# A change to a kernel

A Trainium2 kernel in raw Bass. Each change is traced through the code before it is run; then its result is given, and at the end why.

## The inputs

From the reference program:

~~~python
kernel_name = 'mk_recurrent_d2_jaxref_r8_cf61c7'
~~~

The reference program's inputs, by name, type and shape:

~~~text
L0_attn_x: float32 [1, 1024, 512]
L0_attn_Wqk_w: float32 [128, 512]
L0_attn_Wqk_b: float32 [128]
L0_attn_Wv_w: float32 [64, 512]
L0_attn_Wv_b: float32 [64]
L0_attn_Wo_w: float32 [512, 64]
L0_attn_Wo_b: float32 [512]
L0_ffn_W_base: float32 [512, 512]
L0_ffn_b_base: float32 [512]
L0_ffn_W_router: float32 [8, 512]
L0_ffn_A: float32 [8, 16, 512]
L0_ffn_B: float32 [8, 512, 16]
L1_attn_Wq: float32 [4096, 512]
L1_attn_Wk: float32 [1024, 512]
L1_attn_Wv: float32 [1024, 512]
L1_attn_Wo: float32 [512, 4096]
L1_attn_q_norm_w: float32 [128]
L1_attn_k_norm_w: float32 [128]
L1_ffn_w_up_codes: int32 [704512]
L1_ffn_w_up_absmax: float32 [11008]
L1_ffn_b_up: float32 [1376]
L1_ffn_w_up_lora_a: float32 [512, 16]
L1_ffn_w_up_lora_b: float32 [16, 1376]
L1_ffn_w_down_codes: int32 [704512]
L1_ffn_w_down_absmax: float32 [11008]
L1_ffn_b_down: float32 [512]
L1_ffn_w_down_lora_a: float32 [1376, 16]
L1_ffn_w_down_lora_b: float32 [16, 512]
~~~

## The kernel

This version passes the check below. Parts that the changes do not touch are left out, as marked.

~~~python
import math
import numpy as np
import concourse.bass as bass
from concourse import mybir
from contextlib import ExitStack
F32 = mybir.dt.float32
F32R = mybir.dt.float32r
I32 = mybir.dt.int32
ALU = mybir.AluOpType
ACT = mybir.ActivationFunctionType
AX = mybir.AxisListType
P = 128
TOK, D = 1024, 512
NT, KT = TOK // P, D // P
H0, E0 = 8, 8
NEXP, RANK0 = 8, 16
HKV, GRP, HD = 8, 4, 128
FF, RANK1 = 1376, 16
FT = -(-FF // P)
# ... lines 20 to 28 left out
UNITS, HEADS = 4, 4
NBX = UNITS * NT
W_H, W_L = 0, 5120
WOUT = KT * 768
QT = 10240
KTR = 12288
VN = 14336
PT = 16384
# ... lines 37 to 48 left out
C_BUP = C_QKW + 2
C_SLOPE = C_BUP + FT
C_ISL = C_SLOPE + HKV * GRP
C_EXP = C_ISL + HKV * 5
NCONST = C_EXP + 9
# ... lines 54 to 73 left out
QK_FIRST = ((0, 0), (2, 0), (2, 1))
QK_THEN = ((1, 0), (3, 0), (3, 1), (0, 1), (1, 1))
T_A = {}
for _x in ([("QK",) + x for x in QK_FIRST] + [("VAR", t) for t in range(NT)] + [("QK",) + x for x in QK_THEN]):
    T_A[_x] = NT + len(T_A)
# ... lines 79 to 85 stand in the diff
_b = [("B", 0, m) for m in range(3 * KT)]
FILL = {0: _b[BASE_PRE:10], 1: _b[10:] + [("HN", 0)], 11: [("XB", 0)]}
for _t in range(1, NT):
    _b, _x = [("B", _t, m) for m in range(3 * KT)], 3 * _t - (1 if _t < EARLY else 0)
    FILL.update({_x: _b[:5], _x + 1: _b[5:10], _x + 2: _b[10:] + [("HN", _t)]})
# ... lines 91 to 108 left out
def token_items(s, first, last):
    return [(kind, s - d) for d, kind in enumerate(("OS", "OH", "WO", "LS", "LA", "XT")) if first <= s - d < last]
def head_items(s):
    return token_items(s, 0, EARLY) if s >= 0 else []
def unit_items(x):
    fill = FILL.get(x, []) + head_items(x - EARLY_X)
    first, second, extra = couples(x) if x <= 23 else (None, None, None)
    seq = [("ST", 0)] + ([first] if first else []) + ([("PV", x - 1)] if x else [])
    seq += fill[:2] + [("ST", 1)] + ([second] if second else []) + fill[2:] + ([extra] if extra else [])
    return seq + ([("SH", x // NT + 1)] if x in (7, 15, 23) else [])
M_AT = {("SH", 0): 0}
# ... lines 120 to 122 left out
        M_AT[_i] = _k
# ... lines 124 to 128 left out
STEPS = NT * HKV
# ... lines 130 to 132 left out
def block_of(n):
    return ORDER[n % NT]
def slot_items(n):
    j = n % NT
    nk = block_of(n) + 1
    s1, s2, kv = n + 1 < STEPS, n + 2 < STEPS, n + NT < STEPS
    seq = []
# ... lines 140 to 176 left out
    else:
# ... lines 178 to 195 left out
        put("WO")
# ... lines 197 to 200 left out
        weights("Q", 2, 3)
        keys(5, 6, 7)
    put("QK", when=s2)
    ffn(STEPS - 2, ("FH", 0))
    ffn(STEPS - 1, ("FH", 1), "UP")
    put("E", "DB")
    ffn(STEPS - 2, ("FL", 0))
# ... lines 208 to 232 stand in the diff
S_BASE = S_PRO + 4
W_BASE = len(W_AT)
PV_BASE = UNITS * NT
OT_BASE = 0
EX_PRO = 0
EX_BASE = EX_PRO + 4
C_PRO = {("K", 0, 0): 0, ("K", 0, 1): 1, ("Q", 0, 0): 2, ("Q", 0, 1): 3, ("Q", 0, 2): 4, ("Q", 0, 3): 5,
         ("K", 1, 0): 6, ("K", 1, 1): 7}
def _tables():
    t, s, w, pv = T_BASE, S_BASE, W_BASE, PV_BASE
    c = len(C_PRO)
    sq = 8
    at = {}
# ... lines 246 to 277 left out
AT, T_LAST, S_END, W_END, PV_END, NCHUNK = _tables()
# ... lines 279 to 287 left out
def at(g, i, name):
    if isinstance(g, int):
        return AT[LOOP * g + i, name]
    step = AT[LOOP + i, name] - AT[i, name] if i >= 0 else AT[2 * LOOP + i, name] - AT[LOOP + i, name]
    return g * step + AT[i, name]
# ... lines 293 to 298 left out
def hold(eng, sem, value, passed):
    eng.wait_ge(sem, value)
    if not isinstance(value, int):
        eng.sem_inc(passed, 1)
class Tally:
    def __init__(self, eng, sem, passed):
        self.eng, self.sem, self.passed, self.base, self.n = eng, sem, passed, 0, 0
    def done(self, ins):
        ins.then_inc(self.sem, 1)
        self.n += 1
    def settle(self):
        hold(self.eng, self.sem, self.base + self.n, self.passed)
    def link(self, ins):
        self.done(ins)
        self.settle()
# ... lines 314 to 316 left out
def program(nc, x, w0, w1, codes, absmax, lora, consts, rows, rel, out):
    with ExitStack() as ctx:
        def sb(name, shape, dt=F32):
            return ctx.enter_context(nc.sbuf_tensor(name, shape, dt))
        def sem(name):
            return ctx.enter_context(nc.semaphore(name))
        x1_dram = nc.dram_tensor("x1_scratch", (TOK, D), F32, kind="Internal").ap()
        wd_dram = nc.dram_tensor("dequantised", (P, FT * 1024), F32, kind="Internal").ap()
        XT = sb("XT", [P, 2, KT, TOK], F32R)
# ... lines 326 to 331 left out
        REL = sb("REL", [P, TOK])
        RAW = sb("RAW", [P, 2, RAWC])
        QN = sb("QN", [P, 5 * HD])
        VS = sb("VS", [P, 4, HD])
        DQ = sb("DQ", [P, 4, DQN])
        C = sb("C", [P, NCONST])
        JUNK = sb("JUNK", [P, 10, HD], mybir.dt.bfloat16)
        NM = sb("NM", [P, 8])
        SM = sb("SM", [P, 8])
        RI = sb("RI", [P, 8])
        SQ = sb("SQ", [P, 2, 5])
        SQB = sb("SQB", [P, 2, 5])
        SQC = sb("SQC", [P, 2, 5])
        INV = sb("INV", [P, 2, 5])
        SLC = sb("SLC", [P, 4])
        QKW = sb("QKW", [P, 2])
        ST = sb("ST", [P, 2, 6])
# ... lines 349 to 354 stand in the diff
        MS = sb("MS", [P, 5])
        BQ = sb("BQ", [P, 4])
        RS = sb("RS", [P, 2, 8])
        ON = sb("ON", [P, 2, P])
        LA = DQ[:, :, :].rearrange("p a n -> p (a n)")
        HN = LA[:, 0:1024]
        ROWS = LA[:, 1536:1536 + NROWS]
# ... lines 362 to 364 left out
        XS = [PBF[:, t * D:(t + 1) * D] for t in range(4)]
        XN = [PBF[:, (4 + t) * D:(5 + t) * D] for t in range(4)]
        TMP = [PBF[:, (8 + t) * D:(9 + t) * D] for t in range(4)]
        PT0 = [PBF[:, k * HEADS * D:(k + 1) * HEADS * D] for k in range(2)]
        VF = K2F[:, 0:2048].rearrange("p (b h e) -> p b h e", b=NT, h=H0)
        X1 = [REL[:, 0:D], REL[:, D:2 * D], QN[:, 0:D], VS[:, :, :].rearrange("p a n -> p (a n)")] + XS
        X1N = [TMP[2], TMP[3], TMP[2], TMP[3]] + XN
        KN = [QN[:, 4 * HD:5 * HD]] + [K2F[:, 3072 + k * P:3200 + k * P] for k in range(3)]
# ... lines 373 to 379 left out
        S = [ctx.enter_context(nc.psum_tensor(f"S{k}", [P, 1024], F32)) for k in range(2)]
        T = [ctx.enter_context(nc.psum_tensor(f"T{k}", [P, 512], F32)) for k in range(2)]
        VB = ctx.enter_context(nc.psum_tensor("VB", [P, 512], F32))
        WB = ctx.enter_context(nc.psum_tensor("WB", [P, 512], F32))
# ... lines 384 to 395 left out
        t_full = sem("t_full")
        t_act = sem("t_act")
        t_free = sem("t_free")
        m_full = sem("m_full")
        m_free = sem("m_free")
        s_full = sem("s_full")
        s_free = sem("s_free")
        w_full = sem("w_full")
        w_free = sem("w_free")
        pv_done = sem("pv_done")
# ... lines 406 to 421 left out
        st_exp = sem("st_exp")
        sums_ready = sem("sums_ready")
        on_ready = sem("on_ready")
        vf_clear = sem("vf_clear")
        exp_done = sem("exp_done")
        probs_ready = sem("probs_ready")
        w_high = sem("w_high")
        split = sem("split")
        v_split = sem("v_split")
        squares0 = sem("squares0")
        k0_inv = sem("k0_inv")
        k0_ready = sem("k0_ready")
        squares = sem("squares")
        inv_ready = sem("inv_ready")
        qk_ready = sem("qk_ready")
        var_ready = sem("var_ready")
        rstd_ready = sem("rstd_ready")
# ... lines 439 to 444 stand in the diff
        row_exp = sem("row_exp")
        y_ready = sem("y_ready")
        y_tanh = sem("y_tanh")
        gate_done = sem("gate_done")
# ... lines 449 to 472 left out
        def kv(group, off, n):
            return R[:, KTR + off:KTR + off + n] if group % 2 == 0 else K2[:, off:off + n]
        def kvf(group, off, n):
            return kv(group, off, n).bitcast(F32)
        def w1_view(kind, k, base):
            a, n = w1_place(kind, k)
            if kind != "K":
                return r(base + a, n)
            return r(base + k * 1536, 1536).rearrange("p (k n) -> p k n", k=2)[:, :, 512:768]
        def raw_view(kind, q):
            v = RAW[:, q % 2, 0:512]
            return v.rearrange("p (k n) -> p k n", k=2) if kind == "K" else v
        def y_psum(u):
            if u in (4, 5):
# ... lines 487 to 492 stand in the diff
            return tile((FW_HI, FW_LO)[half][j])[:, kt * P:(kt + 1) * P]
        def down_weights(half, j):
            return tile((FW_HI, FW_LO)[half][j])[:, 512:1024]
        def delta_bank(j, down):
            return VB if down and j >= 2 else WB
        def r(off, n, p=P):
            return R[0:p, off:off + n]
# ... lines 500 to 502 left out
        def _(sp):
            sp.dma_start(C[:, :], consts).then_inc(in_const, 16)
# ... lines 505 to 515 left out
            for t in range(4, NT):
                sp.wait_ge(xn_ready, t - 3)
# ... lines 518 to 650 left out
            row = (FT - 1) * 1024 + 512
# ... lines 652 to 667 left out
                sp.wait_ge(out_y[tt], 32)
        @block.gpsimd
        def _(pool):
            e = nc.gpsimd
            ch = Tally(pool, p_chain, p_passed)
# ... lines 673 to 683 stand in the diff
                ch.link(e.tensor_tensor(RI[:, k:k + 1], SM[:, k:k + 1], C[:, C_EXP + 5:C_EXP + 6], ALU.pow))
                e.tensor_scalar(pb(m, a, 0, L), pb(m, a, 0, L), RI[:, k:k + 1], scale,
                                ALU.mult, ALU.mult).then_inc(probs_ready, 1)
            def inverse_rms(g, m, count, n):
                k = m % 2
                hold(pool, squares, count, p_passed)
                ch.link(e.tensor_scalar(SQB[:, k, 0:n], SQ[:, k, 0:n], 1.0 / HD, RMS_EPS, ALU.mult, ALU.add))
                ch.link(e.tensor_tensor(SQC[:, k, 0:n], SQB[:, k, 0:n], C[:, C_EXP:C_EXP + n], ALU.pow))
                e.tensor_tensor(INV[:, k, 0:n], SQC[:, k, 0:n], C[:, bass.ds(g * 5 + C_ISL, n)], ALU.mult)\
                    .then_inc(inv_ready, 1)
            def inverse_k(b):
                hold(pool, squares0, b + 1, p_passed)
                ch.link(e.tensor_scalar(SQK[:, 1, b:b + 1], SQK[:, 0, b:b + 1], 1.0 / HD, RMS_EPS, ALU.mult, ALU.add))
                e.tensor_tensor(SQK[:, 2, b:b + 1], SQK[:, 1, b:b + 1], C[:, C_EXP:C_EXP + 1], ALU.pow)\
                    .then_inc(k0_inv, 1)
# ... lines 699 to 703 left out
            e.memset(C[FF % P:P, C_BUP + FT - 1:C_BUP + FT], 1.0).then_inc(pad_set, 1)
# ... lines 705 to 708 left out
            for q in range(W0_VAR):
                src, hi, lo, n = L0_CHUNKS[q]
                low_half(q, hi, lo, n)
                rstd(3 + q)
            for q in range(W0_VAR, NL0):
                src, hi, lo, n = L0_CHUNKS[q]
# ... lines 715 to 727 left out
            for t in range(NT):
                hn = HN[:, t * P:(t + 1) * P].rearrange("p (n r) -> p n r", r=RANK0)
                weight = RT[:, 7, t * NEXP:(t + 1) * NEXP].unsqueeze(2).to_broadcast([P, NEXP, RANK0])
                e.tensor_tensor(hn, hn, weight, ALU.mult).then_inc(hn_ready, 1)
            def shift0(u):
# ... lines 733 to 735 left out
                hi = r(PT, 16)
                ch.link(e.tensor_copy(hi, MX[:, :]))
                hi = hi.bitcast(F32).rearrange("p (b h) -> p b h", b=4)
# ... lines 739 to 741 left out
            def add_bias0(t):
                hold(pool, w_free, W_AT["F", t] + 1, p_passed)
                g = G[:, t * D:(t + 1) * D]
                e.tensor_tensor(g, g, ROWS[:, R_BB:R_BB + D], ALU.add).then_inc(y_ready, 1)
            def gate0(t):
# ... lines 747 to 749 left out
                e.tensor_tensor(g, g, TMP[t % 2], ALU.add).then_inc(gate_done, 1)
            def w1_low(kind, group, k):
# ... lines 752 to 754 left out
                e.tensor_tensor(w1_view(kind, k, W_L), raw_view(kind, q), w1_view(kind, k, W_H).bitcast(F32),
                                ALU.subtract).then_inc(split, 1)
            def add_x(t):
                hold(pool, w_free, W_AT["WO", t] + 1, p_passed)
                hold(pool, in_x[t % 4], 16 * (t // 4 + 3), p_passed)
                e.tensor_tensor(X1[t], X1[t], G[:, t * D:(t + 1) * D], ALU.add).then_inc(x1_ready, 1)
            pool.wait_ge(in_rows, 16)
            for x in range(NBX):
# ... lines 763 to 766 left out
                for it in unit_items(x):
                    if it[0] == "MM" and it[2] == LAST:
                        shift0(it[1])
                    elif it[0] == "HN":
                        add_bias0(it[1])
                        if it[1]:
                            gate0(it[1] - 1)
                    elif it[0] == "WO":
# ... lines 775 to 790 stand in the diff
                divide(0, a, P, EX_PRO + a + 1, 1.0)
            def slot(g, i):
                n0 = g * LOOP + i
                known = LOOP * g + i if isinstance(g, int) else i
                L = block_of(i + 1) * P + P
                for it in slot_items(known):
                    if it == "V":
                        b, group = (i - 1) % NT, (i - 1) // NT + 1
                        hold(pool, t_act, at(g, i - 1, "PKV") + 1, p_passed)
                        hold(pool, pv_done, g * 72 + (PV_BASE + (i - 1) // NT * 36), p_passed)
# ... lines 801 to 828 left out
            def add_x1(u):
# ... lines 830 to 833 left out
                e.tensor_tensor(xx, xx, G[:, u * D:(u + 1) * D], ALU.add).then_inc(out_done, 1)
# ... lines 835 to 839 left out
        def _(act):
            e = nc.scalar
            act.wait_ge(in_const, 16)
            def high_xt(k, t):
                act.wait_ge(t_full, k + 1)
                e.activation(XT[:, 0, :, t * P:(t + 1) * P], T[k % 2][:, :].rearrange("p (k n) -> p k n", k=KT),
                             ACT.Copy).then_inc(t_act, 1)
# ... lines 847 to 853 left out
            def qk_halves(i, blk, bank):
                if i >= 2:
                    act.wait_ge(t_free, T_A[("QK",) + (QK_FIRST + QK_THEN)[i - 2]] + 1)
                e.activation(TMP[2 + i % 2], bank[:, :], ACT.Identity, bias=BQ[:, blk:blk + 1],
                             scale=MS[:, 2:3] if blk < 2 else MS[:, 4:5]).then_inc(qk_part, 1)
# ... lines 859 to 881 left out
            def exp0(x, p):
# ... lines 883 to 885 left out
                e.activation(PT0[x % 2][:, p * 1024:(p + 1) * 1024], S[p][:, :], ACT.Exp).then_inc(st_exp, 1)
            def high_hn(g):
                if g == 0:
                    act.wait_ge(xa_full, 1)
                else:
                    act.wait_ge(w_full, W_AT["XB", 0] + 1)
                e.activation(r(OT + g * 1024, 512), (VB, WB)[g][:, :], ACT.Copy).then_inc((xa_high, xb_high)[g], 1)
            def tanh0(t):
# ... lines 894 to 896 left out
                e.activation(TMP[t % 2], G[:, t * D:(t + 1) * D], ACT.Tanh, scale=0.5).then_inc(y_tanh, 1)
            def sums0(u):
                act.wait_ge(pv_done, (u + 1) * NT)
                if u == 3:
                    act.wait_ge(w_full, W_AT["XB", 0] + 1)
                e.activation(SUMS[u], VB[:, :], ACT.Copy).then_inc(sums_ready, 1)
            def w1_high(kind, group, k):
                q = QL1 + C_PRO[kind, group, k]
                act.wait_ge(in_raw[q % 2], 16 * (q // 2 + 1))
                e.activation(w1_view(kind, k, W_H), raw_view(kind, q), ACT.Copy).then_inc(w_high, 1)
            def high_on(t, k, full, high):
                act.wait_ge(full, k + 1)
                if t >= 2:
                    act.wait_ge(w_full, W_AT["WO", t - 2] + 1)
                e.activation(r(PT + 1024 + t % 2 * 256, P), T[k % 2][:, 0:P], ACT.Copy).then_inc(high, 1)
            high_hn(0)
            for x in range(NBX):
                for it in unit_items(x):
# ... lines 915 to 918 left out
                    elif it[0] == "HN":
                        t = it[1]
                        act.wait_ge(w_full, W_AT["F", t] + 1)
                        e.activation(G[:, t * D:(t + 1) * D], WB[:, :], ACT.Copy).then_inc(w_free, 1)
                    elif it[0] == "B" and it[2] == 4:
                        tanh0(it[1] - 1)
                    elif it[0] == "OH":
                        high_on(it[1], M_AT[it], m_full, m_high)
                    elif it[0] == "XT":
                        k, t = M_AT[it], it[1]
                        act.wait_ge(m_full, k + 1)
                        e.activation(XT[:, 0, :, t * P:(t + 1) * P], T[k % 2][:, :].rearrange("p (k n) -> p k n", k=KT),
                                     ACT.Copy).then_inc(m_high, 1)
                if x in HIGH_AT:
                    w1_high(*HIGH_AT[x])
                if x and x % NT == 0:
                    sums0(x // NT - 1)
# ... lines 936 to 947 stand in the diff
                e.activation(VS[:, (m - 2) % 4, :], tk[:, HD:2 * HD], ACT.Copy).then_inc(t_act, 1)
            def high_q(m, tq, bq):
                act.wait_ge(t_full, tq)
                e.activation(r(QT + m % 2 * 1024, 512), bq[:, :], ACT.Copy, scale=QKW[:, 0:1]).then_inc(t_act, 1)
            def high_k(group, b, tk, bk):
                act.wait_ge(t_full, tk)
                e.activation(kv(group, b * P, P), bk[:, 0:P], ACT.Copy, scale=QKW[:, 1:2]).then_inc(t_act, 1)
            def exp1(m, a, L, count):
                act.wait_ge(s_free, count)
# ... lines 957 to 990 stand in the diff
                for ln in todo.get((jj, part), ()):
                    chunk = g * 4 + i // 4
                    to = {0: 1, 4: 2}.get(ln, 3)
                    if ln == 0:
                        act.wait_ge(in_codes, (chunk + 1) * 16)
                        act.wait_ge(out_dq, chunk * 16 + 16)
                    if ln > 1 and to == 3:
                        act.wait_ge(line_used, chunk * 6 + {2: 1, 3: 2, 5: 3, 6: 4, 7: 5}[ln])
                    if ln == 1:
                        act.wait_ge(dq_scaled, chunk + 1)
                    sc, bi = LINES[ln]
                    e.activation(DQ[:, to, :], CODES, ACT.Copy, scale=sc, bias=bi).then_inc(line, 1)
            def slot(g, i):
                known = LOOP * g + i if isinstance(g, int) else i
                n0 = g * LOOP + i
                L = block_of(i + 1) * P + P
                for it in slot_items(known):
                    if it[0] == "T":
                        kb = it[1]
                        c = at(g, i, ("PV", kb))
                        act.wait_ge(t_full, at(g, i, it) + 1)
                        act.wait_ge(pv_done, c - 2)
                        e.activation(r(PT + AT[i, ("PV", kb)] % 3 * 1024, 512), T[AT[known, it] % 2][:, :],
                                     ACT.Copy).then_inc(t_act, 1)
# ... lines 1015 to 1021 stand in the diff
                    elif it == "PKV":
                        if known == 0:
                            act.wait_ge(out_x1[3], 16)
                        squares_k(i + 2, at(g, i, "PKV") + 1, T[AT[known, "PKV"] % 2])
                    elif it == "QK":
                        high_q(i + 2, at(g, i, "QT") + 1, T[AT[known, "QT"] % 2])
                        if (known, "KT") in AT:
                            high_k(i // NT + 1, i % NT, at(g, i, "KT") + 1, T[AT[known, "KT"] % 2])
                    elif it == "E":
                        act.wait_ge(pv_done, at(g, i, ("PV", block_of(i))) + 1)
                        e.activation(r(OT + i % 2 * 1024, 512), VB[:, :], ACT.Copy).then_inc(ot_high, 1)
                    elif it[0] == "CH":
# ... lines 1034 to 1038 left out
                        elif c == 0:
                            act.wait_ge(t_full, at(g, i - 1, "WO") + 1)
                        act.wait_ge(in_raw[(QL1 + AT[known, it]) % 2], raw_count(g, i, it))
                        e.activation(w1_view(kind, c, W_H), raw_view(kind, QL1 + AT[known, it]), ACT.Copy).then_inc(w_high, 1)
                    elif it[0] == "FA":
# ... lines 1044 to 1046 left out
                        e.activation(r(dst, n, STACK), T[AT[known, it] % 2][0:STACK, 0:n], ACT.Copy).then_inc(t_act, 1)
                    elif it == "FB":
                        act.wait_ge(in_lora, 16 * 12)
                        e.activation(r(BU, FT * P, STACK), RAWF[0:STACK, 0:FT * P], ACT.Copy).then_inc(stack_high, 1)
                        e.activation(r(BD, D, STACK), VSF[0:STACK, :], ACT.Copy).then_inc(stack_high, 1)
# ... lines 1052 to 1059 left out
            def high_tile(j):
                act.wait_ge(delta_added, 2 * max(j, FT - 1 if j == FT - 2 else 0) + 2)
                e.activation(tile(FW_HI[j]), STAGE[j % 4], ACT.Copy).then_inc(fw_high, 1)
            def relu(u):
                k, j = up_at(u), u % FT
                act.wait_ge(t_full, k + 1)
                if u >= 2:
                    act.wait_ge(t_free, up_at(u - 2) + 1)
                if u == FT - 1:
                    act.wait_ge(pad_set, 1)
                e.activation(PBF[:, 2048 + u % 2 * 512:2560 + u % 2 * 512], T[k % 2][:, :], ACT.Relu,
                             bias=C[:, C_BUP + j:C_BUP + j + 1]).then_inc(t_act, 1)
# ... lines 1072 to 1092 left out
        def _(dve):
# ... lines 1094 to 1216 left out
            hi = r(PT + 1024, 16)
            ch.link(e.tensor_copy(hi, MX[:, :]))
            e.tensor_scalar(RT[:, 7, :], RT[:, 7, :], 2.0, None, ALU.mult).then_inc(combine_ready, 1)
            hi = hi.bitcast(F32).rearrange("p (b h) -> p b h", b=4)
# ... lines 1221 to 1265 left out
            def gated_output(t):
                dve.wait_ge(gate_done, t + 1)
                dve.wait_ge(w_full, W_AT["WO", t] + 1)
                g = G[:, t * D:(t + 1) * D]
                e.scalar_tensor_tensor(g, WB[:, :], 0.5, g, ALU.mult, ALU.mult).then_inc(w_free, 1)
            def stats_x1(t):
                dve.wait_ge(x1_ready, t + 1)
                if t >= 2:
                    dve.wait_ge(xn_ready, NT + t - 1)
                stats(NT + t, X1[t])
            def apply_x1(t):
                if t in (2, 3):
                    dve.wait_ge(m_full, M_AT["XT", t - 2] + 1)
                elif t == 4:
                    dve.wait_ge(pv_done, PV_BASE)
                apply(NT + t, X1[t], X1N[t])
# ... lines 1282 to 1284 left out
            for x in range(NBX):
                for it in unit_items(x):
# ... lines 1287 to 1294 left out
                    elif it[0] == "OS":
                        if it[1] == 0:
                            dve.wait_ge(bo_high, 1)
                            e.tensor_tensor(R[32:64, PT + 2048:PT + 2560], ROWS[32:64, R_BO:R_BO + D],
                                            R[32:64, PT + 2048:PT + 2560].bitcast(F32), ALU.subtract).then_inc(bo_low, 1)
# ... lines 1300 to 1305 left out
                    elif it[0] == "LS":
                        stats_x1(it[1])
                    elif it[0] == "LA":
                        apply_x1(it[1])
                    elif it[0] == "XT":
                        k, t = M_AT[it], it[1]
                        dve.wait_ge(m_high, H_AT[it] + 1)
                        e.tensor_tensor(XT[:, 1, :, t * P:(t + 1) * P], T[k % 2][:, :].rearrange("p (k n) -> p k n", k=KT),
                                        XT[:, 0, :, t * P:(t + 1) * P].bitcast(F32), ALU.subtract).then_inc(m_free, 1)
            def copy_k(tcount, tk, tprev):
# ... lines 1316 to 1328 stand in the diff
                        .then_inc(qk_ready, 1)
            def low_q(m, tq, bq):
                o = QT + m % 2 * 1024
                dve.wait_ge(t_act, tq)
                e.scalar_tensor_tensor(r(o + 512, 512), bq[:, :], QKW[:, 0:1], rf(o, 512), ALU.mult, ALU.subtract)\
                    .then_inc(t_free, 1)
            def low_k(group, b, tk, bk):
                dve.wait_ge(t_act, tk)
                e.scalar_tensor_tensor(kv(group, TOK + b * P, P), bk[:, 0:P], QKW[:, 1:2], kvf(group, b * P, P),
                                       ALU.mult, ALU.subtract).then_inc(t_free, 1)
            def bias_max(m, a, L, scount, bank):
                hold(dve, s_full, scount, v_passed)
                k = m % 2 * 4 + a
                e.tensor_tensor_reduce(out=pb(m, a, 0, L), in0=bank[:, 0:L], in1=REL[:, TOK - L:TOK],
                                       scale=SLC[:, a:a + 1], scalar=3.0e38, op0=ALU.add, op1=ALU.min,
                                       accum_out=NM[:, k:k + 1]).then_inc(s_free, 1)
            def low_pt(k, c, bank, kc):
# ... lines 1346 to 1368 stand in the diff
                if kind == "OS":
                    dve.wait_ge(t_act, T_AT[x] + 1)
                    normalise(t, T_AT[x], t_full, t_free)
                elif kind == "OH":
                    dve.wait_ge(t_act, T_AT[x] + 1)
                    low_on(t, T_AT[x], t_free)
                elif kind == "WO":
# ... lines 1376 to 1387 stand in the diff
                    low_k(0, t, T_AT[x] + 1, T[T_AT[x] % 2])
                elif kind == "SQ":
                    if t == 0:
                        dve.wait_ge(out_x1[2], 16)
                    scale_q0(t)
                elif kind == "QT":
                    low_q(t, T_AT[x] + 1, T[T_AT[x] % 2])
                elif kind == "S0":
                    for k in range(4):
                        dve.wait_ge(out_x1[k], 32)
# ... lines 1398 to 1404 stand in the diff
                chunk = g * 4 + i // 4
                if jj == 0 and part == 0 and not (isinstance(g, int) and LOOP * g + i == 0):
                    dve.wait_ge(in_absmax, chunk * 16)
                    e.tensor_tensor(DQ[:, 1, :], DQ[:, 1, :], DQ[:, 3, :], ALU.mult).then_inc(dq_scaled, 1)
                todo = {(1, 0): (1,), (1, 1): (2,), (2, 0): (3,), (2, 1): (5,), (3, 0): (6,), (3, 1): (7,)}
                for ln in todo.get((jj, part), ()):
                    dve.wait_ge(line, chunk * 8 + ln + 1)
                    b, op = (1, ALU.min) if ln < 4 else (2, ALU.max)
                    if ln not in (1, 5):
                        dve.wait_ge(line_used, chunk * 6 + {2: 1, 3: 2, 6: 4, 7: 5}[ln])
                    e.tensor_tensor(DQ[:, b, :], DQ[:, b, :], DQ[:, 3, :], op).then_inc(line_used, 1)
                if (jj, part) == (3, 1):
# ... lines 1417 to 1419 left out
                    dve.wait_ge(dq_selected, chunk + 1)
            def slot(g, i):
                known = LOOP * g + i if isinstance(g, int) else i
                n0 = g * LOOP + i
                L = block_of(i + 1) * P + P
                for it in slot_items(known):
# ... lines 1426 to 1436 left out
                    elif it == "WO":
                        dve.wait_ge(t_full, at(g, i, "WO") + 1)
                        t = block_of(i - 1)
                        dve.wait_ge(t_free, at(g, i, "WO"))
                        y, part = G[:, t * D:(t + 1) * D], T[AT[known, "WO"] % 2][:, :]
                        if known <= NT:
                            e.tensor_copy(y, part).then_inc(t_free, 1)
                        else:
                            e.tensor_tensor(y, y, part, ALU.add).then_inc(t_free, 1)
# ... lines 1446 to 1448 left out
                    elif it == "QN":
                        if known + NT < STEPS:
                            scale_qk(i + 2, n0 + 3, at(g, i, "PKV") + 1)
                        else:
                            dve.wait_ge(t_full, at(g, i - 1, "QT") + 1)
# ... lines 1454 to 1540 left out
        def _(pe):
            e = nc.tensor
            def mm3(dst, lh, ll, rh, rl, start, stop):
                e.matmul(dst, lh, rh, start=start, stop=False)
                e.matmul(dst, lh, rl, start=False, stop=False)
                return e.matmul(dst, ll, rh, start=False, stop=stop)
            def xt(half, kt, a, n):
                return XT[:, half, kt, a:a + n]
            def ring(k):
                if isinstance(k, int) and k < 2:
                    return
                pe.wait_ge(t_free, k - 1)
# ... lines 1553 to 1593 left out
            def base_part(t, m):
                if m == 0 and t:
                    pe.wait_ge(w_free, W_AT["F", t])
                kt, c = m // 3, m // 3 * 512
# ... lines 1598 to 1694 left out
            def turn_on(t, k, full):
                pe.wait_ge(on_ready, t + 1)
                e.transpose(T[k % 2][:, 0:P], ON[:, t % 2, :], IDENT).then_inc(full, 1)
            def output0(t, low, count):
                pe.wait_ge(w_free, W_AT["WO", t])
# ... lines 1700 to 1704 left out
                pe.wait_ge(low, count)
                o = PT + 1024 + t % 2 * 256 + P
                e.matmul(WB[:, :], r(o, P), r(WO0_H, D), start=False, stop=False)
                e.matmul(WB[:, :], r(o, P), r(WO0_L, D), start=False, stop=True).then_inc(w_full, 1)
# ... lines 1709 to 1712 left out
            for x in range(NBX):
                for it in unit_items(x):
# ... lines 1715 to 1731 left out
                    elif it[0] == "OH":
                        mring(M_AT[it])
                        pe.wait_ge(m_free, M_AT["OS", it[1]] + 1)
                        turn_on(it[1], M_AT[it], m_full)
                    elif it[0] == "WO":
                        output0(it[1], m_free, M_AT["OH", it[1]] + 1)
                    elif it[0] == "XT":
                        mring(M_AT[it])
                        turn_x(M_AT[it], X1N[it[1]], NT + it[1] + 1, m_full)
            values0(NBX - 1)
            def ring0(k):
                if k >= T_OUT + 2:
# ... lines 1744 to 1765 stand in the diff
                    last = e.transpose(bank[:, a * P:(a + 1) * P], QN[:, a * HD:(a + 1) * HD], IDENT)
                last.then_inc(t_full, 1)
            def transpose_k(k, bank, src):
                ring(k)
                e.transpose(bank[:, 0:P], src, IDENT).then_inc(t_full, 1)
            def scores1(m, a, L, wait_s, wait_t, bank):
                if a == 0:
                    pe.wait_ge(t_free, wait_t)
                if wait_s is not None:
                    pe.wait_ge(s_free, wait_s)
                q = QT + m % 2 * 1024 + a * P
                for c in range(0, L, 512):
                    w = min(512, L - c)
                    last = mm3(bank[:, c:c + w], r(q, P), r(q + 512, P), kv(m // NT, c, w), kv(m // NT, TOK + c, w),
                               True, True)
# ... lines 1781 to 1796 stand in the diff
                    if kind == "OS":
                        turn_sums(b, k, t_full)
                    elif kind == "OH":
                        pe.wait_ge(t_free, T_AT["OS", b] + 1)
# ... lines 1801 to 1816 stand in the diff
                pe.wait_ge(t_free, at(g, i, ("T", kb)) + 1)
                if kb == 0:
                    if not (isinstance(g, int) and LOOP * g + i == 0):
                        pe.wait_ge(ot_low, g * LOOP + i + OT_BASE)
# ... lines 1821 to 1823 left out
                v = 2 * TOK + kb * P
                mm3(VB[:, :], kv(i // NT, v, P), kv(i // NT, v + TOK, P), r(o, 512), r(o + 512, 512),
                    kb == 0, kb == block_of(i)).then_inc(pv_done, 1)
            def output1(g, i, count_ot, k, bank):
# ... lines 1828 to 1836 left out
            def slot(g, i):
                known = LOOP * g + i if isinstance(g, int) else i
                L = block_of(i + 1) * P + P
                started = False
                for it in slot_items(known):
# ... lines 1842 to 1849 left out
                    elif it[0] == "T":
# ... lines 1851 to 1856 left out
                        bank = T[AT[known, it] % 2]
# ... lines 1858 to 1953 left out
def kernel(**inputs):
# ... lines 1955 to 1962 left out
    stacked, bias = [], []
# ... lines 1964 to 2024 left out
~~~

## The check

Each version is built for the chip and then run in the instruction-level simulator with its race detector on. The run must end, and the outputs must be finite and agree with the reference within bounds. A version can fail by a data race, a semaphore race, a deadlock, NaN or inf, wrong values, a read of memory that it has not written, or a refusal by the build. The simulator fills memory that was never written with NaN and refuses most reads of bytes that still belong to an earlier tile. The race detector takes semaphore waits and drains, with what follows from them, as order. Queue order serves between TensorE's matmuls and transposes, except in the row-tile case below; on another engine it does not order a compute instruction's write after an earlier compute instruction's read, whatever the distance. It also counts as data races, when nothing orders them, two engines on one PSUM bank and 32-partition quadrant, reads included; two matmuls from different row tiles of one tiling mode into one bank and quadrant; and two Pool instructions in which different Q7 cores both read or both write the same 16 partitions, the cores being counted from each operand's start partition. A wait on an engine's compute instruction covers its earlier compute instructions. Most reads of SBUF or PSUM bytes last written under another tensor's name are refused, padding included.

## Change 1, to the kernel above

~~~diff
--- before.py
+++ after.py
@@ -79,7 +79,7 @@
 EARLY = 4
 W_AT = {}
 for _x in ([("F", t) for t in range(EARLY)] + [("XB", 0)] + [("F", t) for t in range(EARLY, NT)] + [("WO", t) for t in range(EARLY)]
-           + [("PQ", 0)] + [("WO", t) for t in range(EARLY, NT)] + [("PQ", 1)]):
+           + [("WO", t) for t in range(EARLY, NT)] + [("PQ", 1)]):
     W_AT[_x] = len(W_AT)
 FILL_X = 24
 BASE_PRE = 6
@@ -208,25 +208,22 @@
     ffn(STEPS - 1, ("FL", 1))
     return seq
 T_LN0, T_OUT = 0, 24
-KV_STEP = (0, 0, 1, 2, 6, 7, 8, 10)
-SC_STEP = (1, 1, 2, 3, 7, 8, 9, 11)
-KT_STEP = (2, 3, 4, 5, 8, 9, 10, 11)
-TAIL_STEPS = 12
-def tail_items(k):
-    seq = [("KV", 0), ("PQ", 0)] if k == 0 else []
-    seq += token_items(EARLY + k, EARLY, NT)
-    if k == 9:
-        seq.append(("PQ", 1))
-    seq += [("SC", b) for b in range(NT) if SC_STEP[b] == k]
-    if k == 11:
-        seq.append(("SQ", 1))
-    seq += [("KT", b) for b in range(NT) if KT_STEP[b] == k]
-    seq += [("KV", b) for b in range(1, NT) if KV_STEP[b] == k]
-    return seq + {1: [("SQ", 0)], 2: [("QT", 0)], 11: [("S0", 0), ("QT", 1)]}.get(k, [])
-TAIL = [x for k in range(TAIL_STEPS) for x in tail_items(k)]
+TAIL = [("KV", 0), ("OS", 4), ("KV", 1), ("VL", 0), ("OH", 4), ("OS", 5), ("KV", 2), ("VL", 1), ("WO", 4),
+        ("OH", 5), ("OS", 6), ("KV", 3), ("SC", 0), ("LS", 4), ("WO", 5), ("OH", 6), ("OS", 7), ("VL", 2),
+        ("SC", 1), ("KT", 0), ("LA", 4), ("LS", 5), ("WO", 6), ("OH", 7), ("SC", 2), ("KT", 1), ("XT", 4),
+        ("LA", 5), ("LS", 6), ("WO", 7), ("PQ", 0), ("VL", 3), ("SC", 3), ("KT", 2), ("XT", 5), ("LA", 6),
+        ("LS", 7), ("KV", 4), ("KT", 3), ("XT", 6), ("VL", 4), ("SQ", 0), ("LA", 7), ("KV", 5), ("SC", 4),
+        ("QT", 0), ("XT", 7), ("VL", 5), ("KT", 4), ("KV", 6), ("SC", 5), ("PQ", 1), ("KT", 5), ("KV", 7),
+        ("VL", 6), ("SC", 6), ("KT", 6), ("S0", 0), ("VL", 7), ("SC", 7), ("KT", 7), ("SQ", 1), ("QT", 1)]
+KV_FREE = {}
+for _x in TAIL:
+    if _x[0] in ("VL", "SC"):
+        KV_FREE[_x] = len(KV_FREE)
+def kv_bank(b):
+    return b % 2, b % 4 // 2 * 512
 T_AT = {}
 for _x in TAIL:
-    if _x[0] in ("OS", "OH", "XT", "KT", "KV", "QT"):
+    if _x[0] in ("OS", "OH", "XT", "KT", "QT"):
         T_AT[_x] = T_OUT + len(T_AT)
 T_BASE = T_OUT + len(T_AT)
 S_PRO = 16
@@ -349,6 +346,7 @@
         MV = sb("MV", [P, 2, 2])
         VE = sb("VE", [P, 2])
         RSTD = sb("RSTD", [P, 2])
+        NB = sb("NB", [P, 2])
         SQK = sb("SQK", [P, 3, 8])
         MX = sb("MX", [P, 16])
         MH = sb("MH", [P, 2, 2, 16])
@@ -439,6 +437,11 @@
         xn_ready = sem("xn_ready")
         ones_set = sem("ones_set")
         bo_high = sem("bo_high")
+        kv_full = sem("kv_full")
+        kv_high = sem("kv_high")
+        kv_free = sem("kv_free")
+        q0_full = sem("q0_full")
+        q0_free = sem("q0_free")
         bo_low = sem("bo_low")
         x1_ready = sem("x1_ready")
         row_ready = sem("row_ready")
@@ -487,6 +490,9 @@
                 return (VB, WB)[u - 4][:, :]
             a = u % 4 if u < 4 else u - 6
             return S[a // 2][:, a % 2 * D:(a % 2 + 1) * D]
+        def kv_psum(b, lo, hi):
+            k, o = kv_bank(b)
+            return S[k][:, o + lo:o + hi]
         def tile(block):
             return R[:, block * 1024:(block + 1) * 1024] if block < 21 else K2[:, (block - 21) * 1024:(block - 20) * 1024]
         def up_weights(half, j, kt):
@@ -673,11 +679,16 @@
             def low_half(q, hi, lo, n, np_=P):
                 hold(pool, w_high, q + 1, p_passed)
                 e.tensor_tensor(r(lo, n, np_), RAW[0:np_, q % 2, 0:n], rf(hi, n, np_), ALU.subtract).then_inc(split, 1)
-            def rstd(t):
+            def rstd(t, bias=False):
                 k = t % 2
                 hold(pool, var_ready, t + 1, p_passed)
                 ch.link(e.tensor_scalar(VE[:, k:k + 1], MV[:, k, 1:2], 1.0, LN_EPS, ALU.mult, ALU.add))
-                e.tensor_tensor(RSTD[:, k:k + 1], VE[:, k:k + 1], C[:, C_EXP:C_EXP + 1], ALU.pow).then_inc(rstd_ready, 1)
+                root = e.tensor_tensor(RSTD[:, k:k + 1], VE[:, k:k + 1], C[:, C_EXP:C_EXP + 1], ALU.pow)
+                if bias:
+                    ch.link(root)
+                    ch.link(e.tensor_tensor(NB[:, k:k + 1], MV[:, k, 0:1], RSTD[:, k:k + 1], ALU.mult))
+                    root = e.tensor_scalar(NB[:, k:k + 1], NB[:, k:k + 1], -1.0, 0.0, ALU.mult, ALU.add)
+                root.then_inc(rstd_ready, 1)
             def divide(m, a, L, count, scale):
                 k = m % 2 * 4 + a
                 hold(pool, exp_done, count, p_passed)
@@ -775,16 +786,15 @@
                         add_x(it[1])
                     elif it[0] == "LS":
                         rstd(NT + it[1])
-            for k in range(TAIL_STEPS):
-                for kind, t in tail_items(k):
-                    if kind == "WO":
-                        add_x(t)
-                    elif kind == "LS":
-                        rstd(NT + t)
-                    elif kind == "KV":
-                        inverse_k(t)
-                    elif kind == "PQ":
-                        inverse_rms(0, t, 4 * t + 4, 4)
+            for kind, t in TAIL:
+                if kind == "WO":
+                    add_x(t)
+                elif kind == "LS":
+                    rstd(NT + t, True)
+                elif kind == "KV":
+                    inverse_k(t)
+                elif kind == "PQ":
+                    inverse_rms(0, t, 4 * t + 4, 4)
             w1_low("K", 1, 0)
             w1_low("K", 1, 1)
             for a in range(4):
@@ -936,12 +946,11 @@
                 if x == FILL_X:
                     tanh0(NT - 1)
             sums0(UNITS - 1)
-            def sum_squares(m, wcount, k):
-                act.wait_ge(w_full, wcount)
+            def sum_squares(m, full, count, bank):
+                act.wait_ge(full, count)
                 for a in range(4):
-                    e.activation(JUNK[:, m % 2 * 5 + a, :], WB[:, a * HD:(a + 1) * HD], ACT.Square,
+                    e.activation(JUNK[:, m % 2 * 5 + a, :], bank[:, a * HD:(a + 1) * HD], ACT.Square,
                                  accum_out=SQ[:, m % 2, a:a + 1]).then_inc(squares, 1)
-                return k
             def squares_k(m, tcount, tk):
                 act.wait_ge(t_full, tcount)
                 e.activation(JUNK[:, m % 2 * 5 + 4, :], tk[:, 0:HD], ACT.Square, accum_out=SQ[:, m % 2, 4:5]).then_inc(squares, 1)
@@ -957,34 +966,41 @@
                 k = m % 2 * 4 + a
                 e.activation(pb(m, a, 0, L), pb(m, a, 0, L), ACT.Exp, scale=-1.0, bias=NM[:, k:k + 1],
                              accum_out=SM[:, k:k + 1]).then_inc(exp_done, 1)
-            for s in range(TAIL_STEPS):
-                for x in tail_items(s):
-                    kind, b = x
-                    if kind == "OS":
-                        act.wait_ge(t_act, T_AT[x])
-                        act.sem_inc(t_act, 1)
-                    elif kind == "OH":
-                        high_on(b, T_AT[x], t_full, t_act)
-                    elif kind == "XT":
-                        high_xt(T_AT[x], b)
-                    elif kind == "PQ":
-                        sum_squares(b, W_AT[x] + 1, None)
-                    elif kind == "KV":
-                        k = T_AT[x]
-                        act.wait_ge(t_full, k + 1)
-                        e.activation(JUNK[:, b % 2 * 5 + 4, :], T[k % 2][:, 0:HD], ACT.Square,
-                                     accum_out=SQK[:, 0, b:b + 1]).then_inc(squares0, 1)
-                        e.activation(kv(0, 2 * TOK + b * P, P), T[k % 2][:, HD:2 * HD], ACT.Copy).then_inc(t_act, 1)
-                    elif kind == "KT":
-                        high_k(0, b, T_AT[x] + 1, T[T_AT[x] % 2])
-                    elif kind == "QT":
-                        high_q(b, T_AT[x] + 1, T[T_AT[x] % 2])
-                    elif kind == "S0":
-                        for a in range(4):
-                            exp1(0, a, P, a + 1)
-                    if x == ("KV", NT - 1):
+            def apply_act(t):
+                k = t % 2
+                act.wait_ge(rstd_ready, NT + t + 1)
+                act.wait_ge(x1_ready, t + 1)
+                if t == EARLY:
+                    act.wait_ge(pv_done, PV_BASE)
+                e.activation(X1N[t], X1[t], ACT.Identity, bias=NB[:, k:k + 1], scale=RSTD[:, k:k + 1]).then_inc(xn_ready, 1)
+            for x in TAIL:
+                kind, b = x
+                if kind == "OS":
+                    act.wait_ge(t_act, T_AT[x])
+                    act.sem_inc(t_act, 1)
+                elif kind == "OH":
+                    high_on(b, T_AT[x], t_full, t_act)
+                elif kind == "LA":
+                    apply_act(b)
+                elif kind == "XT":
+                    high_xt(T_AT[x], b)
+                elif kind == "PQ":
+                    sum_squares(b, (q0_full, w_full)[b], (1, W_AT["PQ", 1] + 1)[b], (VB, WB)[b])
+                elif kind == "KV":
+                    act.wait_ge(kv_full, b + 1)
+                    e.activation(JUNK[:, b % 2 * 5 + 4, :], kv_psum(b, 0, HD), ACT.Square, accum_out=SQK[:, 0, b:b + 1])\
+                        .then_inc(squares0, 1)
+                    e.activation(kv(0, 2 * TOK + b * P, P), kv_psum(b, HD, 2 * HD), ACT.Copy).then_inc(kv_high, 1)
+                    if b == NT - 1:
                         w1_high("K", 1, 0)
                         w1_high("K", 1, 1)
+                elif kind == "KT":
+                    high_k(0, b, T_AT[x] + 1, T[T_AT[x] % 2])
+                elif kind == "QT":
+                    high_q(b, T_AT[x] + 1, T[T_AT[x] % 2])
+                elif kind == "S0":
+                    for a in range(4):
+                        exp1(0, a, P, a + 1)
             def lines(g, i, part):
                 jj = i % 4
                 todo = {(1, 0): (0, 1), (1, 1): (2,), (2, 0): (3, 4), (2, 1): (5,), (3, 0): (6,), (3, 1): (7,)}
@@ -1015,7 +1031,7 @@
                     elif it[0] == "EX":
                         exp1(i + 1, it[1], L, at(g, i, ("S", it[1])) + (1 - S_PRO))
                     elif it == "PQ":
-                        sum_squares(i + 2, at(g, i, "PQ") + 1, None)
+                        sum_squares(i + 2, w_full, at(g, i, "PQ") + 1, WB)
                     elif it == "WO":
                         act.wait_ge(t_act, at(g, i, "WO"))
                         act.sem_inc(t_act, 1)
@@ -1316,13 +1332,13 @@
                 dve.wait_ge(t_act, tcount)
                 dve.wait_ge(t_full, tprev)
                 e.tensor_copy(QN[:, 4 * HD:5 * HD], tk[:, 0:HD]).then_inc(t_free, 1)
-            def scale_qk(m, icount, tcopy):
+            def scale_qk(m, icount, tcopy, bank=WB, free=w_free):
                 dve.wait_ge(inv_ready, icount)
                 k = m % 2
                 q = e.tensor_tensor(QN[:, 0:4 * HD].rearrange("p (a n) -> p a n", a=4),
-                                    WB[:, :].rearrange("p (a n) -> p a n", a=4),
+                                    bank[:, :].rearrange("p (a n) -> p a n", a=4),
                                     INV[:, k, 0:4].unsqueeze(2).to_broadcast([P, 4, HD]), ALU.mult)
-                q.then_inc(w_free, 1)
+                q.then_inc(free, 1)
                 if tcopy is not None:
                     dve.wait_ge(t_free, tcopy)
                     e.tensor_scalar(QN[:, 4 * HD:5 * HD], QN[:, 4 * HD:5 * HD], INV[:, k, 4:5], None, ALU.mult)\
@@ -1346,23 +1362,21 @@
                 dve.wait_ge(t_act, k)
                 o = PT + kc % 3 * 1024
                 e.tensor_tensor(r(o + 512, 512), bank[:, :], rf(o, 512), ALU.subtract).then_inc(t_free, 1)
-            def copies0(b):
-                k = T_AT["KV", b]
-                dve.wait_ge(t_act, k + 1)
+            def low_v0(b):
+                dve.wait_ge(kv_high, b + 1)
+                e.tensor_tensor(kv(0, 3 * TOK + b * P, P), kv_psum(b, HD, 2 * HD), kvf(0, 2 * TOK + b * P, P),
+                                ALU.subtract).then_inc(kv_free, 1)
+            def scale0(b):
+                dve.wait_ge(kv_high, b + 1)
+                dve.wait_ge(k0_inv, b + 1)
                 if b >= 4:
                     dve.wait_ge(t_full, T_AT["KT", b - 4] + 1)
-                ch.done(e.tensor_copy(KN[b % 4], T[k % 2][:, 0:HD]))
-                e.tensor_tensor(kv(0, 3 * TOK + b * P, P), T[k % 2][:, HD:2 * HD], kvf(0, 2 * TOK + b * P, P),
-                                ALU.subtract).then_inc(t_free, 1)
-            def scale0(b):
-                dve.wait_ge(k0_inv, b + 1)
-                ch.settle()
-                e.tensor_scalar(KN[b % 4], KN[b % 4], SQK[:, 2, b:b + 1], None, ALU.mult).then_inc(k0_ready, 1)
+                e.tensor_scalar(KN[b % 4], kv_psum(b, 0, HD), SQK[:, 2, b:b + 1], None, ALU.mult).then_inc(kv_free, 1)
             def scale_q0(m):
                 if m:
                     dve.wait_ge(t_full, T_AT["QT", m - 1] + 1)
-                scale_qk(m, m + 1, None)
-                dve.wait_ge(w_free, W_AT["PQ", m] + 1)
+                scale_qk(m, m + 1, None, (VB, WB)[m], (q0_free, w_free)[m])
+                dve.wait_ge(*((w_free, W_AT["PQ", 1] + 1) if m else (q0_free, 1)))
                 dve.sem_inc(qk_ready, 1)
             for x in TAIL:
                 kind, t = x
@@ -1376,12 +1390,10 @@
                     gated_output(t)
                 elif kind == "LS":
                     stats_x1(t)
-                elif kind == "LA":
-                    apply_x1(t)
                 elif kind == "XT":
                     low_xt(T_AT[x], t)
-                elif kind == "KV":
-                    copies0(t)
+                elif kind == "VL":
+                    low_v0(t)
                 elif kind == "SC":
                     scale0(t)
                 elif kind == "KT":
@@ -1398,7 +1410,7 @@
                     dve.wait_ge(out_dq, 16)
                     for a in range(4):
                         bias_max(0, a, P, S_PRO + a + 1, S[a % 2])
-            dve.wait_ge(t_free, T_BASE)
+            dve.wait_ge(kv_free, 2 * NT)
             dve.sem_inc(v_split, NT)
             def combine(g, i, part):
                 jj = i % 4
@@ -1744,22 +1756,24 @@
                     pe.wait_ge(t_free, k - 1)
                 else:
                     pe.wait_ge(m_free, M_END)
-            def project_q(row, wait_w, chunk):
-                pe.wait_ge(w_free, wait_w)
+            def project_q(row, wait_w, chunk, bank=WB, full=w_full):
+                if wait_w is not None:
+                    pe.wait_ge(w_free, wait_w)
                 for kt in range(KT):
                     pe.wait_ge(split, chunk(kt) + (QL1 + 1))
                     c = kt * 768
-                    last = mm3(WB[:, :], xt(0, kt, row * P, P), xt(1, kt, row * P, P), r(W_H + c, 512),
+                    last = mm3(bank[:, :], xt(0, kt, row * P, P), xt(1, kt, row * P, P), r(W_H + c, 512),
                                r(W_L + c, 512), kt == 0, kt == KT - 1)
-                last.then_inc(w_full, 1)
-            def project_kv(row, k, bank, chunk):
-                ring(k)
+                last.then_inc(full, 1)
+            def project_kv(row, k, bank, chunk, full=t_full):
+                if k is not None:
+                    ring(k)
                 pe.wait_ge(split, chunk + (QL1 + 1))
                 for kt in range(KT):
                     c = kt * 768 + 512
                     last = mm3(bank[:, 0:256], xt(0, kt, row * P, P), xt(1, kt, row * P, P), r(W_H + c, 256),
                                r(W_L + c, 256), kt == 0, kt == KT - 1)
-                last.then_inc(t_full, 1)
+                last.then_inc(full, 1)
             def transpose_q(k, bank):
                 ring(k)
                 for a in range(4):
@@ -1781,16 +1795,30 @@
                 last.then_inc(s_full, 1)
             for x in TAIL:
                 kind, b = x
-                if kind == "PQ":
+                if kind == "PQ" and b == 0:
+                    pe.wait_ge(sums_ready, UNITS)
+                    project_q(block_of(b), None, lambda kt: C_PRO["Q", 0, kt], VB, q0_full)
+                elif kind == "PQ":
+                    pe.wait_ge(t_free, T_AT["XT", block_of(b)] + 1)
                     project_q(block_of(b), W_AT[x], lambda kt: C_PRO["Q", 0, kt])
+                elif kind == "KV":
+                    if b < EARLY:
+                        pe.wait_ge(m_free, M_AT["XT", b] + 1)
+                    else:
+                        pe.wait_ge(t_free, T_AT["XT", b] + 1)
+                    if b >= 4:
+                        pe.wait_ge(kv_free, max(KV_FREE["VL", b - 4], KV_FREE["SC", b - 4]) + 1)
+                    else:
+                        pe.wait_ge(st_exp, 2 * NBX)
+                    project_kv(b, None, kv_psum(b, 0, 2 * HD), C_PRO["K", 0, 1], kv_full)
                 elif kind == "WO":
                     output0(b, t_free, T_AT["OH", b] + 1)
                 elif kind == "S0":
                     for a in range(4):
                         if a < 2:
-                            pe.wait_ge(st_exp, 2 * NBX)
+                            pe.wait_ge(kv_free, max(KV_FREE["VL", 4 + a], KV_FREE["SC", 4 + a]) + 1)
                         scores1(0, a, P, a - 1 if a >= 2 else None, max(T_AT["KT", 0], T_AT["QT", 0]) + 1, S[a % 2])
-                elif kind in ("OS", "OH", "XT", "KV", "KT", "QT"):
+                elif kind in ("OS", "OH", "XT", "KT", "QT"):
                     k = T_AT[x]
                     if kind in ("OS", "OH", "XT") or k < T_OUT + 2:
                         ring0(k)
@@ -1801,16 +1829,12 @@
                         turn_on(b, k, t_full)
                     elif kind == "XT":
                         turn_x(k, X1N[b], NT + b + 1, t_full)
-                    elif kind == "KV":
-                        if b < EARLY:
-                            pe.wait_ge(m_free, M_AT["XT", b] + 1)
-                        else:
-                            pe.wait_ge(t_free, T_AT["XT", b] + 1)
-                        project_kv(b, k, T[k % 2], C_PRO["K", 0, 1])
                     elif kind == "KT":
                         pe.wait_ge(k0_ready, b + 1)
                         transpose_k(k, T[k % 2], KN[b % 4])
                     else:
+                        if b:
+                            pe.wait_ge(kv_free, 2 * NT)
                         pe.wait_ge(qk_ready, b + 1)
                         transpose_q(k, T[k % 2])
             def values1(g, i, kb):
~~~

### Trace

1. Hunks in order.
- `W_AT` loses `("PQ",0)`.
- `TAIL` becomes a flat list with `VL` items. `KV_FREE` and `kv_bank` are new, and `T_AT` loses `KV`.
- SBUF gains `NB` [P,2]. Semaphores `kv_full`, `kv_high`, `kv_free`, `q0_full`, `q0_free` are new. `kv_psum` views S.
- Pool: `rstd(t, bias)` writes `NB`; its tail loop is flat.
- ACT: `sum_squares` takes a bank, `apply_act` is new, KV reads S.
- DVE: `scale_qk` takes bank and semaphore, `copies0` becomes `low_v0`, `scale0` reads PSUM, LA is gone. The final wait moves from `t_free` to `kv_free`.
- PE: PQ 0 goes to VB, KV to S, new waits stand before S0 and QT 1.

2. T counts. The order is OS4 24, OH4 25, OS5 26, OH5 27, OS6 28, OH6 29, OS7 30, KT0 31, OH7 32, KT1 33, XT4 34, KT2 35, XT5 36, KT3 37, XT6 38, QT0 39, XT7 40, KT4..7 41..44, QT1 45. `T_BASE` is 46, formerly 54, so parity is kept. PE, ACT and DVE all walk `TAIL` and raise `t_full`, `t_act`, `t_free` once per such item. ACT's OS item does so by `sem_inc` after `wait_ge(t_act, T_AT[x])`. Entries 24 and 25 go through `ring0` with `M_END`. The counts agree.

3. W counts. WO3, WO4..7, PQ1 is the order of `W_AT`, and WO4..7, PQ1 that of `TAIL`. WO4 waits for WO3's free. PQ1 waits `w_free` at its own index, which is WO7 freed. `W_BASE` is `len(W_AT)`, so the loop follows.

4. KV banks. b=0..3 take S0.0, S1.0, S0.1, S1.1, and b+4 reuses the bank of b. Can KV0 overwrite scores still being read? `pe.wait_ge(st_exp, 2 * NBX)` covers all exp reads. `KV_FREE`: VL0 0, VL1 1, SC0 2, VL2 3, SC1 4, SC2 5, VL3 6, SC3 7, VL4 8, SC4 9, VL5 10, SC5 11, VL6 12, SC6 13, VL7 14, SC7 15. KV4 waits 3, KV5 5, KV6 6, KV7 8, all from items earlier in `TAIL`. Only DVE raises `kv_free`, in that order.

5. Bank conflict between ACT and DVE inside S? ACT does Square and then Copy with `.then_inc(kv_high, 1)`; both VL and SC wait `kv_high >= b+1`, which covers the Square too. Each matmul group is alone in its 2 KiB bank, so the bank-wide `first_mm` clear that the Trainium skill's PSUM page describes hurts no open group.

6. S0 writes S[a%2][0:128], banks last used by KV4 and KV5. The waits are 10 and 12, so DVE, and through `kv_high` ACT, are out. KV6 and KV7 sit in the second banks. The wide scores of slot 0 come after QT1, before which PE has `wait_ge(kv_free, 2 * NT)`. Closed.

7. VB for PQ0. The earlier reader is `sums0(3)`; PE waits `sums_ready, UNITS`. ACT waits `q0_full` 1, four `squares`, Pool `inv_ready`, DVE scales and raises `q0_free`, then `qk_ready`. ACT's and DVE's reads of VB are thus ordered. The first `values1` has no `ot_low` wait, but PE has passed `qk_ready` 1 at QT0. Closed.

8. JUNK slot `b%2*5+4` is shared by KV0 and KV2 on ACT, and the old ring no longer separates them. Does anything order these writes? OS5 between them does `act.wait_ge(t_act, 26)`, and count 26 is OH4's activation, queued after KV0 and KV1. So KV2 and KV3 follow both. KV4 waits `t_free` of XT4, whose ACT half comes after KV2; KV5 follows XT5, KV6 follows XT6 (after KV4), KV7 follows XT7 (after KV5). Ordered.

9. `rstd` with bias. The chain is VE, link, RSTD, link, NB = mean*rstd, link, NB times -1, `rstd_ready`. NB is written before ACT reads it, and x*rstd - mean*rstd is the layer norm. Reuse at t=6: `stats_x1(6)` waits `xn_ready >= 13`, which is LA4 on ACT, and Pool waits `var_ready` after that. t=7 waits 14, LA5, which precedes LS7. t=4 and 5 wait 11 and 12, DVE's LA2 and LA3. MV, RSTD and NB have no open write after read.

10. `xn_ready` now has two raisers, DVE up to 12 and ACT from 13. Could ACT's raise come before LA3's? ACT waits `rstd_ready` 13, from Pool after `var_ready` from `stats(NT + 4)`, queued on DVE after LA3. A wait on an engine's compute instruction covers its earlier compute instructions, so the order is fixed. PE's XT4 waits 13. No semaphore race.

11. `apply_act` operands: SBUF in and out, [P,1] bias and scale; `Identity` with such a bias and scale is the form `qk_halves` uses. The Trainium skill's ScalarE page allows per-partition pointer operands. XN lies on PT0[1] (columns 2048..4095), and `pv_done, PV_BASE` is awaited at t=4. X1[4..7] come from Pool through `x1_ready`. Later DVE writes into PBF at S0 follow `low_xt` of XT7, hence ACT's XT7, hence LA7.

12. KN. SC4..SC7 wait the `t_full` of KT0..KT3 before rewriting `KN[b % 4]`. `k0_ready` is raised in order, and each KT follows its SC. The DVE Tally loses eight `done` calls together with their `settle`. QN columns 0..511 hold X1[2]; SQ0 waits `out_x1[2]`, and DVE's own LA2 read is covered by the `xn_ready` waits. SQ1 waits QT0's `t_full`.

13. V halves. ACT writes VN only after `kv_full`, raised by PE after the last `values0`. `low_v0` follows `kv_high`. `v_split` is raised after `kv_free` 16, which covers all V halves. K halves were once covered by `T_BASE` as well; `scores1` waits on `t_free` itself, and its value in slot 0 stands in left-out lines. QT1 is still the last T entry, so a wait on it covers KT7.

14. Weights. `w1_high("K",1,·)` overwrites K columns after `kv_full` 8, when every KV matmul has finished. PQ1 comes before KV7 in the PE queue and reads other columns. PQ1 waits XT of `block_of(1)`; ORDER is left out, but a wait on XT7 is possible since XT7 precedes PQ1.

15. Deadlock walk. Pool reaches PQ0 after WO7; that needs DVE LS6, which needs ACT LA4, which needs Pool LS4. ACT PQ0 needs PE PQ0, itself after XT4 and WO7. OH6 waits WO4, OH7 waits WO5. KV4 needs XT4 freed. S0 needs SC5 and, for its operands, QT0 and KT0. QT1 needs VL7 and SC7, and SC7 needs only KT3. Every wait points backward in `TAIL`.

16. Space and legality: NB adds 8 bytes per partition of data and there are five more semaphores. Reading PSUM on DVE with one tensor input there is legal, and Pool touches SBUF only.

17. Forecast: no fault in the printed lines. The riskiest access is the KV projection into S, closed by the `st_exp`, `kv_high` and `kv_free` waits; next are ACT's JUNK rewrites, closed by the OS5 wait on `t_act` and, from KV4 on, by PE's XT waits on `t_free`. What remains open is only what the left-out lines may hold about slot 0 waits and ORDER.

Verdict before the run: it passes the check (chance of passing: 84 in 100).

### Result

The version deadlocked.

~~~text
DeadlockException: Deadlock detected!
simulate(): machine quiescent with 11 timeline(s) still parked — deadlock:
  Core 0: PE is stuck at I-10479 (EventSemaphore, just before kernel.py:1784): k0_ready (Sem165) is 0 and must be >= 1. Nothing found on this core adds to it.
  Core 0: ACT is stuck at I-2821 (Activation, kernel.py:963): t_full (Sem128) is 31 and must be >= 32. PE I-10480 (Matmult, kernel.py:1784) would add 1, but comes 1 instruction after I-10479, where PE is stuck; 566 more instructions would add to it.
  Core 0: SP is stuck at I-121 (DMACopy, kernel.py:555): x1_ready (Sem180) is 6 and must be >= 7. PL I-677 (TensorTensor, kernel.py:771) would add 1, but comes 5 instructions after I-668, where PL is stuck; 1 more instruction would add to it.
  Core 0: DVE is stuck at I-6346 (TensorScalarPtr, kernel.py:1353): t_act (Sem129) is 31 and must be >= 32. ACT I-2821 (Activation, kernel.py:963) would add 1, but ACT is stuck at it; 566 more instructions would add to it.
  Core 0: PL is stuck at I-668 (TensorScalarPtr, kernel.py:685)
~~~

## Trying a fix

PE holds at KT 0: `k0_ready` is 0, must be 1, and the message finds nothing that adds to it. Change 1 made `scale0` end in `.then_inc(kv_free, 1)` where it had ended in `.then_inc(k0_ready, 1)`, yet the KT branch still has `pe.wait_ge(k0_ready, b + 1)`. Step 12's claim that `k0_ready` is raised is false. KT 0 is T entry 31, so ACT waits for `t_full` 32 and DVE in `low_k` for `t_act` 32. LS 5 lies behind that on DVE, so Pool's `rstd` likely waits there (its line is cut), and SP lacks `x1_ready` 7. PE needs an order after SC b. `kv_free` supplies it: only DVE raises it, and `KV_FREE` numbers its raises. Waiting on that count leaves every raise alone; the other new semaphores have raisers.

~~~diff
--- before.py
+++ after.py
@@ -1831,5 +1831,5 @@
                         turn_x(k, X1N[b], NT + b + 1, t_full)
                     elif kind == "KT":
-                        pe.wait_ge(k0_ready, b + 1)
+                        pe.wait_ge(kv_free, KV_FREE["SC", b] + 1)
                         transpose_k(k, T[k % 2], KN[b % 4])
                     else:
~~~

SC 0 is raise 2 of `kv_free`, so KT 0 waits for 3; the waits for KT 1 to KT 7 are 5, 6, 8, 10, 12, 14 and 16. Each SC precedes its KT in `TAIL`, so no cycle arises, and the count covers the write of `KN[b % 4]`. No count, bank or space total moves. The risk is a fault behind the deadlock: the rest of the tail and the loop have not run, and parts are left out. Chance of passing: 80 in 100.

The patched version passed the check.

The run confirms that the lost raise was the only fault the check finds; a chip run was not made. The patch cures it: PE again waits for the write of `KN[b % 4]`, and no other wait is changed. The count also covers the VL items numbered before SC b, which precede it on DVE anyway, so no order is added beyond what the old raise gave. `k0_ready = sem("k0_ready")` now serves no printed line and could go if no left-out line uses it.

## Why change 1 failed

A wait that stays in the code needs raises of its semaphore that still reach its value. When a completion moves to another semaphore, each wait that counted it has to move with it, be given another raise, or take a lower value or go if its order is kept some other way. Before the change, `scale0` raised `k0_ready` once per block, and that ordered PE's transpose after the write of `KN[b % 4]`.

A chip would hang too: by the printed code, nothing raises the semaphore that PE waits on. The Trainium skill's page on debugging hangs lists an unsatisfiable semaphore wait as a cause.

The trace in hindsight. Step 12 went wrong with "`k0_ready` is raised in order"; that each KT follows its SC in `TAIL` is true. The diff prints both sides: the removed line of `scale0` carries the old raise, the added line the new one, and the KT branch keeps its wait as context. Step 4 had already counted the SC items as raisers of `kv_free`, so the facts to refute step 12 were at hand.

Step 15 repeated the error. Its "Every wait points backward in `TAIL`" is false for the wait on `k0_ready`, which has no raise to point to; the step listed KT0 as an operand of S0 and never asked which instruction raises the semaphore that KT0 waits on. Its "SC7 needs only KT3" is false too, though it does not decide the case: `scale0` also waits for `kv_high` 8 and `k0_inv` 8 there. Step 17 is false for the same reason: it found "no fault in the printed lines" and left only the left-out lines open.

Steps 2 and 4 hold in the numbers that decide the case: KT0 is T entry 31, and SC0 is index 2 of `KV_FREE`. The patched version relies on that numbering and passed.

To carry over. When a change moves an instruction's `then_inc` to another semaphore, list every remaining wait on the old semaphore and name the raises that still bring it to the value waited for.
